# A change to a kernel

A Trainium2 kernel in raw Bass for eight cores. Each change is traced through the code before it is run; then its result is given, and at the end why.

## The inputs

From the reference program:

~~~python
kernel_name = 'mk_seq_preln_d1_jaxref_1024_8910de'
def setup_inputs(seed: int = 0):
    np.random.seed(seed)
    _w = jnp.asarray
    def _L0_attn_setup():
        import math
        import jax, jax.numpy as jnp
        import numpy as np
        N_HEADS = 16
        D_EMBED = 1024
        key = jax.random.key(seed)
        ks = jax.random.split(key, 5)
        b, l, d = (2, 2048, D_EMBED)
        return {'x': jax.random.normal(ks[0], (b, l, d), dtype=jnp.float32), 'w_in': jax.random.normal(ks[1], (3 * d, d), dtype=jnp.float32) * 0.02, 'b_in': jax.random.normal(ks[2], (3 * d,), dtype=jnp.float32) * 0.02, 'w_out': jax.random.normal(ks[3], (d, d), dtype=jnp.float32) * 0.02, 'b_out': jax.random.normal(ks[4], (d,), dtype=jnp.float32) * 0.02}
    _L0_attn_in = _L0_attn_setup()
    def _L0_ffn_setup():
        import jax, jax.numpy as jnp
        import numpy as np
        DIM = 1024
        def _reference_tuple_inner(x, W_r, W_k, W_v, mu_r, mu_k):
            B, T, C = x.shape
            x_prev = jnp.concatenate([jnp.zeros((B, 1, C), x.dtype), x[:, :-1, :]], axis=1)
            xr = mu_r * x + (1.0 - mu_r) * x_prev
            xk = mu_k * x + (1.0 - mu_k) * x_prev
            r = jax.nn.sigmoid(jnp.einsum('btc,dc->btd', xr, W_r))
            k = jnp.einsum('btc,dc->btd', xk, W_k)
            k_act = jnp.square(jax.nn.relu(k))
            out = r * jnp.einsum('btc,dc->btd', k_act, W_v)
            new_state = x[:, -1, :]
            return (out, new_state)
        key = jax.random.key(seed)
        ks = jax.random.split(key, 6)
        B, T, C = (8, 2048, DIM)
        x = jax.random.normal(ks[0], (B, T, C), dtype=jnp.float32)
        s = 1.0 / np.sqrt(C)
        W_r = jax.random.uniform(ks[1], (C, C), jnp.float32, -s, s)
        W_k = jax.random.uniform(ks[2], (C, C), jnp.float32, -s, s)
        W_v = jax.random.uniform(ks[3], (C, C), jnp.float32, -s, s)
        mu_r = jax.random.uniform(ks[4], (C,), jnp.float32)
        mu_k = jax.random.uniform(ks[5], (C,), jnp.float32)
        return {'x': x, 'W_r': W_r, 'W_k': W_k, 'W_v': W_v, 'mu_r': mu_r, 'mu_k': mu_k}
    _L0_ffn_in = _L0_ffn_setup()
    _d = {
        "L0_attn_x": _L0_attn_in["x"],
        "L0_attn_w_in": _L0_attn_in["w_in"],
        "L0_attn_b_in": _L0_attn_in["b_in"],
        "L0_attn_w_out": _L0_attn_in["w_out"],
        "L0_attn_b_out": _L0_attn_in["b_out"],
        "L0_ffn_W_r": _L0_ffn_in["W_r"],
        "L0_ffn_W_k": _L0_ffn_in["W_k"],
        "L0_ffn_W_v": _L0_ffn_in["W_v"],
        "L0_ffn_mu_r": _L0_ffn_in["mu_r"],
        "L0_ffn_mu_k": _L0_ffn_in["mu_k"],
    }
    _x0 = _d["L0_attn_x"]
    _d["L0_attn_x"] = jax.random.normal(jax.random.fold_in(jax.random.key(seed), 1), (16, 2048, 1024), dtype=_x0.dtype)
    del _x0
    return _d
~~~

## The kernel

This version passes the check below. Parts that the changes do not touch are left out, as marked.

~~~python
import numpy as np
import ml_dtypes
import concourse.bass as bass
import concourse.mybir as mybir
from concourse.bass_utils import run_bass_kernel_spmd
from contextlib import ExitStack
F32 = mybir.dt.float32
BF16 = mybir.dt.bfloat16
AF = mybir.ActivationFunctionType
OP = mybir.AluOpType
NH, DH, C, T = 16, 64, 1024, 2048
NCH = 8
NSEQ = 2
NWIN = 8
BIG = 3.0e38
EPS = 1e-5
RT_HALF = 0.7071067811865476
WIDX = {m: 2 * i for i, m in enumerate(("K", "Q", "V", "O", "F", "R", "G"))}
CAST_ORDER = (4, 5, 6, 7, 0, 8, 9, 10, 12, 11, 13, 2, 3, 1)
N_DIRECT = 4
HX, HR = 2, 3
HEAD = 12
def k_slot(s, c):
    return c if s == 0 else (8 + c if c < 4 else c - 4)
def pair_no(w, d, lt):
    return 32 * w + (4 * d + lt if w < 7 else 8 * lt + d)
def pair_of(p):
    w, i = p // 32, p % 32
    return (w, i // 4, i % 4) if w < 7 else (w, i % 8, i // 8)
def window_groups(w):
    at = {i: [] for i in range(64)}
    def put(i, *item):
        at[i].append(item)
    if w == 0:
        for d in range(7):
            for b in range(4):
                put(8 * d + b, "grp", "K", 0, d + 1, b)
            put(8 * d + 4, "grp", "Q", 0, d + 1, 0)
        for d in range(8):
            put(56 + d, "grp", "Q", 1, d, 0)
        for i in range(8):
            put(7 * i + 3, "cast", CAST_ORDER[i])
        for t in range(6):
            put(0, "xl", 16 + t)
        for t in range(16):
            put(3 * t + 2, "ln1", 16 + t)
            put(3 * t + 4, "norm", "ln1", 16 + t)
            if t + 6 < 16:
                put(3 * t + 4, "xl", 22 + t)
    if w > 0:
        post_groups(put, w - 1, 2 if w == 4 else 0)
        if w < 7 and w != 4:
            for d in range(8):
                put(54 + d, "grp", "Q", w + 1, d, 0)
        if w == 1:
            for i in range(5):
                put((14, 22, 30, 38, 44)[i], "cast", CAST_ORDER[8 + i])
            put(0, "hT", HR, 1, 1, w)
            put(8, "hT", 0, 1, 0, w)
            for c in range(4):
                put((8, 9, 18, 19)[c], "grp", "K", 1, c, 1)
                put(20 + c, "grp", "K", 1, c, 0)
            put(26, "hT", 0, 0, 2, w)
        elif w == 2:
            put(24, "cast", CAST_ORDER[13])
            put(0, "hT", HR, 1, 3, w)
            put(8, "hT", 1, 1, 2, w)
            for c in range(4):
                put((8, 9, 18, 19)[c], "grp", "K", 1, c, 3)
                put(20 + c, "grp", "K", 1, c, 2)
            put(26, "hT", 1, 0, 3, w)
        elif w == 3:
            put(8, "hT", 0, 1, 0, w)
        elif w == 4:
            put(0, "hT", HX, 1, 2, w)
            put(0, "hT", HR, 1, 3, w)
            put(8, "hT", 1, 1, 1, w)
            for i, (c, b) in zip((8, 9) + tuple(range(18, 32)),
                                 [(c, b) for b in (2, 3, 0, 1) for c in range(4, 8)]):
                put(i, "grp", "K", 1, c, b)
            for d in range(8):
                put(56 + d, "grp", "Q", 5, d, 0)
        elif w in (5, 6):
            put(8, "hT", (w - 1) % 2, 1, w - 3, w)
# ... lines 85 to 87 left out
    else:
        last_block(put)
    return at
def last_block(put):
    for half in range(2):
        for lt in range(4):
            put(18 + 4 * half + lt, "grp", "V", 7, half, lt)
    for lt in range(3):
        put((20, 36, 52)[lt], "alpha", 7, lt)
        put((36, 38, 53)[lt], "vmul", 7, lt)
    for lt in range(4):
        put((50, 51, 53, 54)[lt], "xload", 7, lt)
    for lt in range(3):
        for half in range(2):
            put(54 + 2 * lt + half, "grp", "O", 7, half, lt)
        put(57 + 2 * lt, "ln2", 7, lt)
        if lt < 2:
            put(59 + 2 * lt, "norm", "ln2", 7, lt)
    put(62, "mixk", 7, 0)
def last_stages(add):
    add(("norm", "ln2", 7, 2))
    add(("alpha", 7, 3))
    add(("vmul", 7, 3))
    add(("mixr", 7, 0))
    add(("mixk", 7, 2))
    add(("mixk", 7, 1))
    for half in range(2):
        add(("grp", "O", 7, half, 3))
    add(("grp", "R", 7, 0, 0))
    add(("ln2", 7, 3))
    add(("norm", "ln2", 7, 3))
    add(("mixr", 7, 1))
    add(("mixr", 7, 2))
    add(("mixk", 7, 3))
    add(("mixr", 7, 3))
    add(("grp", "R", 7, 1, 0))
    for part in range(2):
        for c in range(8):
            add(("grp", "F", 7, c, part))
    for lt in range(1, 4):
        for half in range(2):
            add(("grp", "R", 7, half, lt))
    for half in range(2):
        for lt in range(4):
            add(("grp", "G", 7, half, lt))
def post_groups(put, w, late):
    put(1, "alpha", w)
    for half in range(2):
        for lt in range(4):
            put(4 * half + lt, "grp", "V", w, half, lt)
    for lt in range(4):
        for half in range(2):
            put(10 + 2 * lt + half, "grp", "O", w, half, lt)
        put(12 + 2 * lt, "ln2", w, lt)
        put(14 + 2 * lt, "norm", "ln2", w, lt)
    turn = {0: 20, 1: 20, 3: 24}.get(w, 18)
    for lt in range(4):
        put(max(turn, 15 + 2 * lt), "mixk", w, lt)
    if w == 6:
        late = -1
    for lt in range(4):
        put(27 + late + 2 * lt, "mixr", w, lt)
    for c in range(8):
        put(30 + late + c, "grp", "F", w, c, 0)
    for half in range(2):
        for lt in range(4):
            r_at = 38 + lt if half == 0 else (46, 47, 49, 51)[lt]
            g_at = 42 + lt if half == 0 else (48, 50, 52, 53)[lt]
            put(r_at + late, "grp", "R", w, half, lt)
            put(g_at + late, "grp", "G", w, half, lt)
            put(g_at + late + (1 if w == 6 and half == 1 else 3), "store", w, half, lt)
def build_order():
    order = [("xl", n) for n in range(HEAD)]
    pend = []
    def add(item):
        if item[0] == "grp":
            while pend:
                order.append(("ev",) + pend.pop(0))
            order.append(item)
            pend.append(item[1:])
        else:
            order.append(item)
    for n in range(18):
        if n < 16:
            order.append(("ln1", n))
        if 1 <= n < 17:
            order.append(("norm", "ln1", n - 1))
            if n - 1 + HEAD < 16:
                order.append(("xl", n - 1 + HEAD))
        if n >= 2:
            order.append(("turn", n - 2))
            for at, g in ((5, ("K", 0, 0, 0)), (7, ("Q", 0, 0, 0)), (9, ("K", 0, 0, 1)),
                          (12, ("K", 0, 0, 2)), (15, ("K", 0, 0, 3))):
                if n - 2 == at:
                    add(("grp",) + g)
    for w in range(NWIN):
        at = window_groups(w)
        for i in range(64):
            p, mh = 32 * w + i // 2, i % 2
            order.append(("score", p, mh))
            while pend:
                order.append(("ev",) + pend.pop(0))
            order.append(("rowb", p, mh))
            if mh == 0 and p > 0:
                order.append(("exp", 2 * p - 1))
            if mh == 1:
                order.append(("exp", 2 * p))
            if w > 0 and not any(item[0] == "grp" for item in at[i]):
                order.append(("fill", p))
            for item in at[i]:
                add(item)
    while pend:
        order.append(("ev",) + pend.pop(0))
    order.append(("exp", 511))
    last_stages(add)
    while pend:
        order.append(("ev",) + pend.pop(0))
    return order
IN_ROWS = {("R", 1): 3, ("F", 0): 4, ("F", 1): 5, ("G", 0): 6}
def row_place(r):
    if r < 64:
        return r % 3
    return (3, 1, 2, 0)[r % 4] if r < 496 else (1, 2, 0)[(r - 496) % 3]
def row_of(loc):
    i = (3, row_place(509), row_place(510), row_place(511))[loc - 3]
    return i, max(r for r in range(512) if row_place(r) == i)
def group_weight(kind, a, b, c):
    if kind in ("K", "Q"):
        return WIDX[kind] + b // 4
    if kind == "F":
        return WIDX[kind] + b // 4
    return WIDX[kind] + b
def group_block(kind, a, b, c):
    if kind == "K":
        return (a, c)
    return (a // 4, a % 4)
def plan():
    order = build_order()
    gno, wslot, loads = {}, {}, []
    slots = [[None, -1], [None, -1], [None, -1]]
    hbuf = {(0, b): [b, 0] for b in range(4)}
# ... lines 229 to 231 left out
    mixwait = {}
    for item in order:
        if item[0] == "grp":
            g = len(gno)
            gno[item[1:]] = g
            q = group_weight(*item[1:])
            hit = [i for i in range(3) if slots[i][0] == q]
            if item[2] == 7 and (item[1], group_weight(*item[1:]) % 2) in IN_ROWS:
                i = IN_ROWS[item[1], group_weight(*item[1:]) % 2]
                if all(ld[1] != i for ld in loads):
                    loads.append((q, i, -1))
            elif hit:
                i = hit[0]
            else:
                i = min(range(3), key=lambda j: slots[j][1])
                loads.append((q, i, slots[i][1]))
                slots[i][0] = q
            if i < 3:
                slots[i][1] = g
            n_in_slot = sum(1 for ld in loads if ld[1] == i)
            wslot[item[1:]] = (i, n_in_slot)
            if item[1] in ("K", "Q", "V"):
# ... lines 254 to 272 left out
    by_group = {}
    at_row = {i: n for n, (q, i, g) in enumerate(loads) if i >= 3}
    for n, (q, i, g) in enumerate(loads):
        if g >= 0:
            by_group.setdefault(g, []).append(n)
    g = -1
    for item in order:
        out.append(item)
        if item == ("ln1", 9):
            out.append(("wload", 0))
        if item == ("ln1", 12):
            out.append(("wload", 1))
        if item == ("score", 2, 0):
# ... lines 286 to 288 left out
        if item == ("vmul", 7, 3):
            out.append(("wload", at_row[4]))
            out.append(("wload", at_row[5]))
        if item == ("norm", "ln2", 7, 3):
            out.append(("wload", at_row[6]))
            out.append(("wload", len(loads) - 1))
        if item[0] == "grp":
            g += 1
            for n in by_group.get(g, []):
                if n < len(loads) - 1:
                    out.append(("wload", n))
    return out, gno, wslot, loads, hwait, hready, mixwait
def build_program():
    nc = bass.Bass("TRN2", target_bir_lowering=False)
    x_in = nc.dram_tensor("x_in", [NSEQ, T, C], F32, kind="ExternalInput")
    wpk = nc.dram_tensor("wpk", [14, 128, 4096], F32, kind="ExternalInput")
    cols_in = nc.dram_tensor("cols_in", [128, 48], F32, kind="ExternalInput")
    ident_in = nc.dram_tensor("ident_in", [128, 128], BF16, kind="ExternalInput")
    out_tm = nc.dram_tensor("out_tm", [NSEQ, T, C], F32, kind="ExternalOutput")
    hscr = nc.dram_tensor("hscr", [NSEQ, T, C], BF16, kind="Internal")
    wscr = nc.dram_tensor("wscr", [14, 128, 4096], BF16, kind="Internal")
    bscr = nc.dram_tensor("bscr", [3, 2048], BF16, kind="Internal")
    ctx = ExitStack()
    A = ctx.enter_context
    def sb(name, cols, dt):
        return A(nc.sbuf_tensor(name, [128, cols], dt))
    kb = sb("kb", 12 * 2048, BF16)
    qb = sb("qb", 9 * 512, BF16)
    srow = sb("srow", 3 * 2048, F32)
    wbuf = sb("wbuf", 3 * 4096, BF16)
    hts = [sb("hT0", 4096, BF16), sb("hT1", 4096, BF16), sb("xkT", 4096, BF16), sb("xrT", 4096, BF16)]
    xkT, xrT = hts[HX], hts[HR]
# ... lines 321 to 328 left out
    opb = sb("opb", 4 * 512, BF16)
    ident = sb("ident", 128, BF16)
    bias3 = sb("bias3", 2048, BF16)
    ones3 = sb("ones3", 128, BF16)
# ... lines 333 to 338 left out
    rz = sb("rz", 64, F32)
    alpha = sb("alpha", 128, F32)
    nm = sb("nm", 8, F32)
    st = sb("st", 4 * 12, F32)
    mv = sb("mv", 4 * 2, F32)
    rs_t = sb("rs_t", 4 * 4, F32)
    half_neg = sb("half_neg", 1, F32)
    sg = [A(nc.psum_tensor("sg%d" % i, [128, 1024], F32)) for i in range(3)]
    pacc = [A(nc.psum_tensor("pacc%d" % i, [128, 512], F32)) for i in range(2)]
    order, gno, wslot, loads, hwait, hready, mixwait = plan()
    def sem(name):
        return A(nc.semaphore(name))
    s_const = sem("cols_loaded")
    s_bpart = sem("bias_part")
    s_bst = sem("bias_stored")
    s_bias = sem("bias_loaded")
    s_w0 = [sem("w_first%d" % i) for i in range(2)]
    s_turn = sem("tile_turned")
    s_tv = sem("turned_out_dve")
    s_ta = sem("turned_out_act")
    s_d7 = sem("last_diff_made")
    s_m7 = sem("last_scaled_made")
# ... lines 361 to 375 left out
    BF = [sem("bank_free0"), sem("bank_free1")]
# ... lines 377 to 394 left out
    s_fin = sem("sum_made")
    s_ini = sem("init_made")
    block = A(nc.Block())
    def ev(g):
        return BF[g % 2], g // 2 + 1
    norm_no, tr_cnt, st_cnt = {}, {}, {}
    ntr, nst = [0] * 4, [0] * 8
    hb_free, tr_of, st_of = {}, {}, {}
    for item in order:
        if item[0] in ("ln1", "ln2"):
            n = len(norm_no)
            norm_no[item] = n
            hb_free[n] = ntr[n % 4]
            if item[0] == "ln2":
                ntr[n % 4] += 1
                tr_of[n] = ntr[n % 4]
            if item[0] == "ln1" and item[1] >= 8:
                nst[n % 8] += 1
                st_of[n] = nst[n % 8]
    x_cnt, xs_n = {}, [0] * 6
    for item in order:
        if item[0] == "xl":
            if item[1] < 16:
                x_cnt[item] = (item[1] % HEAD, item[1] // HEAD + 1)
# ... lines 419 to 422 left out
        elif item[0] == "xload":
            xs_n[2 + item[2]] += 1
            x_cnt[item] = (2 + item[2], xs_n[2 + item[2]])
    n_direct = [sum(1 for ld in loads[:N_DIRECT] if ld[1] == i) for i in range(7)]
    def ln1_x(n):
        i, cnt = x_cnt[("xl", n)]
        return (head_x[i], s_head[i], 16 * cnt) if n < 16 else (xs[i][:, :], s_x[i], 16 * cnt)
    def row_buf(i):
        return x_ln[:, :] if i == 3 else srow[:, i * 2048:(i + 1) * 2048]
    def w_place(loc):
        return wbuf[:, loc * 4096:(loc + 1) * 4096] if loc < 3 else row_buf(row_of(loc)[0]).bitcast(BF16)
    def w_cols(label, m):
        o = (label[2] % 4) * 1024 + m * 128
        return w_place(wslot[label][0])[:, o:o + 128]
    def w_rows(label, m):
        return w_place(wslot[label][0])[:, m * 512:(m + 1) * 512]
    def s_full(r):
        return row_buf(row_place(r))
    def s_rows(r, mh):
        return s_full(r)[:, mh * 1024:(mh + 1) * 1024]
    row_free, last_row = {}, {}
    for r in range(512):
        row_free[r] = last_row.get(row_place(r), -1)
        last_row[row_place(r)] = r
    def turned(n):
        return sg[n % 3][:, 0:512].bitcast(BF16)
    def hb_tile(n):
        if 8 <= n < 32:
            return kb[:, 16384 + (n % 8) * 1024:16384 + (n % 8 + 1) * 1024]
        return hb[:, (n % 4) * 1024:(n % 4 + 1) * 1024]
    def tb(i):
        return tmp[:, i * 512:(i + 1) * 512]
    def tr(w, k):
        return tb(k % 4) if w < 6 else tb((k + 2) % 4)
    def h2(hf, lt, shift):
        o = 16 + lt * 128 + shift
        return h2T.rearrange("p (m c) -> p m c", m=8)[:, 4 * hf:4 * hf + 4, o:o + 128]
    def tile3(t, hf, lt):
        return t.rearrange("p (m c) -> p m c", m=8)[:, 4 * hf:4 * hf + 4, lt * 128:(lt + 1) * 128]
    def v7(k):
        return kb[:, 4 * 2048 + k * 1024:4 * 2048 + (k + 1) * 1024].bitcast(F32)
    def last_t(hf):
        return v7(3 + 4 * hf).rearrange("p (m c) -> p m c", m=4)
    def opt_of(w):
        return optT if w < 7 else hts[0]
    def f_cols(w, part):
        return (0, 512) if w < 7 else ((0, 384) if part == 0 else (384, 512))
    def tmix(w, hf):
        t = opb[:, hf * 1024:(hf + 1) * 1024].bitcast(F32) if w < 6 else tb(2 + hf)
        return t.rearrange("p (m c) -> p m c", m=4)
    def ob(w, k):
        return tb(k % 4) if w < 6 else tb(k % 2)
    def mu3(o, hf):
        return cols[:, o + 4 * hf:o + 4 * hf + 4].unsqueeze(2).to_broadcast([128, 4, 128])
    def fvt(i):
        return fv[:, i * 512:(i + 1) * 512]
    @block.tensor
    def _(e):
        done = 0
        for item in order:
            kind = item[0]
            if kind == "fill":
                w, d, lt = pair_of(item[1])
                e.wait_ge(*ev(done - 2))
                for m in range(6):
                    e.matmul(pacc[done % 2][:, :], ident[:, :], kb[:, k_slot(w // 4, d) * 2048:k_slot(w // 4, d) * 2048 + 512],
                             start=True, stop=True)
            elif kind == "score":
                _, p, mh = item
                w, d, lt = pair_of(p)
                if lt == 0:
                    need = [gno[("K", w // 4, d, 2 * mh)], gno[("K", w // 4, d, 2 * mh + 1)], gno[("Q", w, d, 0)]]
                    for g in need:
                        e.wait_ge(*ev(g))
                n = 2 * p + mh
                if n > 0:
                    e.wait_ge(s_row, 2 * n - 1)
                qo = ((8 * w + d) % 9) * 512 + lt * 128
                ko = k_slot(w // 4, d) * 2048 + mh * 1024
                for h in range(2):
                    for ab in range(2):
                        r0 = ab * 64
                        mm = e.matmul(sg[(2 * n + ab) % 3][:, h * 512:(h + 1) * 512],
                                      qb[r0:r0 + 64, qo:qo + 128],
                                      kb[r0:r0 + 64, ko + h * 512:ko + (h + 1) * 512],
                                      start=True, stop=True, tile_position=(r0, 0))
                        if h == 1:
                            mm.then_inc(s_sc, 1)
            elif kind == "turn":
                n = item[1]
                if n == 0:
                    e.wait_ge(s_const, 32)
                e.wait_ge(s_norm, n + 1)
                if n >= 3:
                    k = n - 3
                    e.wait_ge(s_ta if k % 2 else s_tv, k // 2 + 1)
                for m in range(8):
                    mm = e.transpose(turned(n)[:, m * 128:(m + 1) * 128],
                                     hb_tile(n)[:, m * 128:(m + 1) * 128], ident[:, :])
                mm.then_inc(s_turn, 1)
            elif kind == "grp":
                label = item[1:]
                what, a, b, c = label
                g = gno[label]
                done = g + 1
                i, n = wslot[label]
                if g < 5:
                    e.wait_ge(s_w0[i], 16)
                elif n <= n_direct[i]:
                    e.wait_ge(s_wd[i], 16 * n)
                else:
                    e.wait_ge(s_w[i], 16 * (n - n_direct[i]))
                if what in ("K", "Q", "V"):
                    buf, nh = hready[label]
                    if nh == 0:
                        e.wait_ge(s_tv, 2 * buf + 2)
                        e.wait_ge(s_ta, 2 * buf + 2)
                    else:
                        e.wait_ge(s_hT[buf], 16 * nh)
# ... lines 542 to 555 left out
                if g >= 2:
                    e.wait_ge(*ev(g - 2))
                f0, f1 = f_cols(a, c) if what == "F" else (0, 512)
                po = pacc[g % 2][:, 0:f1 - f0]
                if what in ("V", "O"):
                    if g == gno[("V", 0, 0, 0)]:
                        e.wait_ge(s_bias, 16)
                        e.wait_ge(s_ini, 3)
                    bc = (0 if what == "V" else 1024) + b * 512
                    e.matmul(po, ones3[0:3, :], bias3[0:3, bc:bc + 512], start=True, stop=False)
                for m in range(8):
                    if what in ("K", "Q"):
# ... lines 568 to 576 left out
    def _(e):
        for item in order:
            kind = item[0]
            if kind in ("score", "rowb"):
                _, p, mh = item
                n = 2 * p + mh
                for ab in ((0,) if kind == "score" else (1,)):
                    r = 2 * p + ab
                    e.wait_ge(s_sc, 2 * n + ab + 1)
                    col = nm[:, (r % 4) * 2 + mh:(r % 4) * 2 + mh + 1]
                    src = sg[(2 * n + ab) % 3][:, :]
                    if mh == 0:
                        if row_free[r] >= 0:
                            e.wait_ge(s_exp, row_free[r] + 1)
# ... lines 591 to 594 left out
                    else:
                        e.wait_ge(s_row, 4 * p + ab + 1)
                        e.tensor_scalar(s_rows(r, 1), src, 1.0, nm[:, (r % 4) * 2:(r % 4) * 2 + 1],
                                        op0=OP.mult, op1=OP.min, accum_out=col).then_inc(s_row, 1)
            elif kind in ("ln1", "ln2"):
                n = norm_no[item]
                j = n % 4
                if kind == "ln1":
                    src, sem_x, cnt = ln1_x(item[1])
                    e.wait_ge(sem_x, cnt)
                else:
# ... lines 606 to 608 left out
                    else:
                        e.wait_ge(*ev(gno[("O", w, 0, lt)]))
                        e.wait_ge(*ev(gno[("O", w, 1, lt)]))
                    src = xr_[lt]
                if n >= 4:
# ... lines 614 to 617 left out
                e.bn_aggr(mv[:, 2 * j:2 * j + 2], st[:, j * 12:(j + 1) * 12]).then_inc(s_mv, 1)
            elif kind == "turn" and item[1] % 2 == 0:
                n = item[1]
                e.wait_ge(s_turn, n + 1)
                e.tensor_copy(hts[n // 4].rearrange("p (m c) -> p m c", m=8)[:, :, (n % 4) * 128:(n % 4 + 1) * 128],
                              turned(n).rearrange("p (m c) -> p m c", m=8)).then_inc(s_tv, 1)
            elif kind == "mixk" and item[1] == 7 and item[2] >= 2:
                _, w, lt = item
# ... lines 626 to 651 left out
            elif kind == "vmul" and item[2] == 3:
                e.wait_ge(s_al, 22)
                for half in range(2):
                    e.wait_ge(*ev(gno[("V", 7, half, 3)]))
                    if half == 0:
                        for j in range(4):
                            e.wait_ge(s_opt[j], 32 * 8 if j < 3 else 32 * 7)
                    al = alpha[:, 64 + 48 + 8 * half:64 + 48 + 8 * half + 8]
                    t3 = v7(4 * half + 3).rearrange("p (h d) -> p h d", h=8)
                    o3 = opb[:, (2 + half) * 512:(3 + half) * 512].rearrange("p (h d) -> p h d", h=8)
                    e.tensor_tensor(o3, t3, al.unsqueeze(2).to_broadcast([128, 8, 64]), op=OP.mult).then_inc(s_vp7, 1)
            elif kind == "alpha" and item[1] == 7:
                lt = item[2]
                e.wait_ge(s_exp, 448 + 16 * (lt + 1))
# ... lines 666 to 669 left out
                e.wait_ge(s_al, 14 + 2 * lt + 1)
                e.tensor_tensor(alpha[:, zo:zo + 16], zb[:, zo:zo + 16], rz[:, 16 * lt:16 * lt + 16],
                                op=OP.mult).then_inc(s_al, 1)
            elif kind == "alpha":
                w = item[1]
                e.wait_ge(s_exp, 64 * (w + 1))
                if w >= 2:
                    e.wait_ge(s_vp, 8 * (w - 1))
                z = zb[:, (w % 2) * 64:(w % 2) * 64 + 64]
                e.reciprocal(rz[:, :], z).then_inc(s_al, 1)
                e.wait_ge(s_al, 2 * w + 1)
                e.tensor_tensor(alpha[:, (w % 2) * 64:(w % 2) * 64 + 64], z, rz[:, :],
                                op=OP.mult).then_inc(s_al, 1)
            elif kind == "ev":
                label = item[1:]
                what, a, b, c = label
                g = gno[label]
                if what == "O" and a == 7 and c == 3:
                    e.wait_ge(s_x[x_cnt[("xload", a, c)][0]], 16 * x_cnt[("xload", a, c)][1])
                    e.wait_ge(s_grp, g + 1)
                    xh = xr_[c][:, b * 512:(b + 1) * 512]
                    e.tensor_tensor(xh, pacc[g % 2][:, :], xh, op=OP.add).then_inc(BF[g % 2], 1)
                elif what == "G" and a == 7:
                    k = 4 * b + c
                    e.wait_ge(*ev(gno[("R", a, b, c)]))
                    e.wait_ge(s_grp, g + 1)
                    e.scalar_tensor_tensor(v7(k), v7(k), 1.0, pacc[g % 2][:, :],
                                           op0=OP.add, op1=OP.mult).then_inc(BF[g % 2], 1)
                    e.wait_ge(*ev(g))
                    xh = xr_[c][:, b * 512:(b + 1) * 512]
                    e.tensor_tensor(xh, v7(k), xh, op=OP.add).then_inc(s_fin7, 1)
    @block.scalar
    def _(e):
        e.wait_ge(s_const, 32)
        e.wait_ge(s_ini, 2)
        for item in order:
            kind = item[0]
            if kind == "exp":
                r = item[1]
                p, ab = r // 2, r % 2
                w, d, lt = pair_of(p)
                e.wait_ge(s_row, 4 * p + 3 + ab)
                zc = (w % 2) * 64 + lt * 16 + 2 * d + ab
                e.activation(s_full(r), s_full(r), AF.Exp,
                             bias=nm[:, (r % 4) * 2 + 1:(r % 4) * 2 + 2], scale=-1.0,
                             accum_out=zb[:, zc:zc + 1]).then_inc(s_exp, 1)
            elif kind == "turn" and item[1] % 2 == 1:
                n = item[1]
                e.wait_ge(s_turn, n + 1)
                e.activation(hts[n // 4].rearrange("p (m c) -> p m c", m=8)[:, :, (n % 4) * 128:(n % 4 + 1) * 128],
                             turned(n).rearrange("p (m c) -> p m c", m=8), AF.Copy).then_inc(s_ta, 1)
            elif kind == "norm":
                n = norm_no[item[1:]]
                j = n % 4
                src = ln1_x(item[2])[0] if item[1] == "ln1" else xr_[item[3]]
                if 4 <= n < 8:
                    e.wait_ge(s_turn, n - 3)
                elif 16 <= n < 24:
                    e.wait_ge(s_turn, n - 7)
                    e.wait_ge(s_hst[n % 8], 16 * st_of[n - 8])
                elif 24 <= n < 32:
                    e.wait_ge(s_hst[n % 8], 16 * st_of[n - 8])
                elif n >= 36:
                    e.wait_ge(s_tr[j], 16 * hb_free[n])
                e.wait_ge(s_rstd, 3 * n + 3)
                e.activation(hb_tile(n), src[:, :], AF.Identity,
                             bias=rs_t[:, 4 * j + 2:4 * j + 3], scale=rs_t[:, 4 * j + 1:4 * j + 2]).then_inc(s_norm, 1)
            elif kind == "ev":
                label = item[1:]
                what, a, b, c = label
                g = gno[label]
                if what == "K":
# ... lines 742 to 747 left out
                    o = k_slot(a, b) * 2048 + c * 512
                    e.activation(kb[:, o:o + 512], pacc[g % 2][:, :], AF.Identity,
                                 bias=cols[:, b:b + 1]).then_inc(BF[g % 2], 1)
                elif what == "Q":
# ... lines 752 to 754 left out
                    e.wait_ge(s_grp, g + 1)
                    e.activation(qb[:, (n % 9) * 512:(n % 9 + 1) * 512], pacc[g % 2][:, :], AF.Identity,
                                 bias=bq8[:, b:b + 1], scale=-0.125).then_inc(BF[g % 2], 1)
                elif what == "V":
# ... lines 759 to 765 left out
                    e.wait_ge(s_grp, g + 1)
                    e.activation(tb(k % 4) if a < 7 else v7(k), pacc[g % 2][:, :], AF.Copy).then_inc(BF[g % 2], 1)
                elif what == "O" and (a < 7 or c < 3):
                    k = 2 * c + b
# ... lines 770 to 777 left out
                    e.wait_ge(s_grp, g + 1)
                    e.activation(ob(a, k), pacc[g % 2][:, :], AF.Copy).then_inc(BF[g % 2], 1)
                elif what == "F":
                    k = 8 * c + b
                    if k < 4 and a < 6:
                        e.wait_ge(s_oa, 8 * a + k + 5)
                    elif k < 2:
                        e.wait_ge(s_oa, 8 * (a + 1) if a < 7 else 62)
                    else:
                        e.wait_ge(s_ka, 8 * a + k - (3 if a < 6 else 1))
                    e.wait_ge(s_grp, g + 1)
                    f0, f1 = f_cols(a, c)
                    e.activation(ob(a, k)[:, 0:f1 - f0], pacc[g % 2][:, 0:f1 - f0], AF.Relu,
                                 scale=RT_HALF).then_inc(BF[g % 2], 1)
                elif what == "G" and a < 7:
                    n = 8 * a + 4 * b + c
                    if n >= 2:
                        e.wait_ge(s_gu, n - 1)
                    e.wait_ge(s_grp, g + 1)
                    e.activation(fvt(n % 2), pacc[g % 2][:, :], AF.Copy).then_inc(BF[g % 2], 1)
                elif what == "R":
                    k = 4 * b + c
                    if a == 7 and c < 3:
                        e.wait_ge(s_vp, 62)
                    elif a == 7:
                        e.wait_ge(s_xr7, 4)
                    elif k >= 4:
                        e.wait_ge(s_fin, 8 * a + k - 3)
                    elif a < 6:
                        e.wait_ge(s_ka, 8 * a + k + 5)
                    else:
                        if k < 2:
                            e.wait_ge(s_xr, 8 * (a + 1))
                        e.wait_ge(s_ka, 8 * (a + 1))
                    e.wait_ge(s_grp, g + 1)
                    e.activation(tr(a, k) if a < 7 else v7(k), pacc[g % 2][:, :], AF.Tanh, scale=0.5).then_inc(BF[g % 2], 1)
    @block.gpsimd
    def _(e):
        for n in range(2):
            q, i, g = loads[n]
            e.dma_start(wbuf[:, i * 4096:i * 4096 + 1024], wpk[q, :, 0:1024]).then_inc(s_w0[i], 16)
        e.memset(half_neg[:, :], -0.5).then_inc(s_ini, 1)
        e.memset(bass.AP(h2T, 15, [[8 * 528, 128], [528, 8]]), 0.0).then_inc(s_prev, 1)
        e.wait_ge(s_const, 32)
        e.tensor_scalar(bq8[:, :], cols[:, 8:16], -0.125, None, op0=OP.mult).then_inc(s_ini, 1)
        for item in order:
            kind = item[0]
            if item == ("xl", 22):
                e.memset(ones3[:, :], 1.0).then_inc(s_ini, 1)
                rest = cols[:, 32:48]
                for i in range(3):
                    part = bpart[:, 16 * i:16 * (i + 1)]
                    e.tensor_copy(part, rest).then_inc(s_bpart, 1)
                    e.wait_ge(s_bpart, 2 * i + 1)
                    if i < 2:
                        left = brest[:, 16 * i:16 * (i + 1)]
                        e.tensor_tensor(left, rest, part, op=OP.subtract).then_inc(s_bpart, 1)
                        e.wait_ge(s_bpart, 2 * i + 2)
                        rest = left
            if kind == "wload" and item[1] < 2:
                q, i, g = loads[item[1]]
                e.dma_start(wbuf[:, i * 4096 + 1024:(i + 1) * 4096], wpk[q, :, 1024:4096]).then_inc(s_wd[i], 16)
            elif kind == "wload" and item[1] < N_DIRECT:
                q, i, g = loads[item[1]]
                if g >= 0:
                    e.wait_ge(s_grp, g + 1)
                e.dma_start(wbuf[:, i * 4096:(i + 1) * 4096], wpk[q, :, :]).then_inc(s_wd[i], 16)
            elif kind == "cast":
                q = item[1]
                e.dma_start(wscr[q, :, :], wpk[q, :, :]).then_inc(s_cast[q], 16)
            elif kind in ("ln1", "ln2"):
                n = norm_no[item]
                j = n % 4
                if n == 0:
                    e.wait_ge(s_ini, 2)
                if n >= 4:
                    e.wait_ge(s_norm, n - 3)
                e.wait_ge(s_mv, n + 1)
                e.tensor_scalar(rs_t[:, 4 * j:4 * j + 1], mv[:, 2 * j + 1:2 * j + 2], float(EPS), None,
                                op0=OP.add).then_inc(s_rstd, 1)
                e.wait_ge(s_rstd, 3 * n + 1)
                e.tensor_tensor(rs_t[:, 4 * j + 1:4 * j + 2], rs_t[:, 4 * j:4 * j + 1], half_neg[:, :],
                                op=OP.pow).then_inc(s_rstd, 1)
                e.wait_ge(s_rstd, 3 * n + 2)
                e.tensor_scalar(rs_t[:, 4 * j + 2:4 * j + 3], mv[:, 2 * j:2 * j + 1], rs_t[:, 4 * j + 1:4 * j + 2], -1.0,
                                op0=OP.mult, op1=OP.mult).then_inc(s_rstd, 1)
            elif kind == "vmul" and item[2] < 3:
                _, w, lt = item
                e.wait_ge(s_al, 14 + 2 * lt + 2)
                for half in range(2):
                    k, n = 4 * half + lt, 56 + 2 * lt + half
                    e.wait_ge(*ev(gno[("V", 7, half, lt)]))
                    if lt < 2:
                        e.wait_ge(s_opt[n % 4], 32 * 7)
                    else:
                        e.wait_ge(s_opt[0], 32 * 7 + 16 * (half + 1))
                    al = alpha[:, 64 + 16 * lt + 8 * half:64 + 16 * lt + 8 * half + 8]
                    t3 = v7(k).rearrange("p (h d) -> p h d", h=8)
                    o3 = opb[:, (n % 4) * 512:(n % 4 + 1) * 512].rearrange("p (h d) -> p h d", h=8)
# ... lines 877 to 909 left out
            elif kind == "mixr" and (item[1] < 7 or item[2] < 2):
# ... lines 911 to 923 left out
                if lt == 3:
# ... lines 925 to 928 left out
                    else:
                        e.tensor_copy(first, bass.AP(h2T, 527, [[8 * 528, 128], [528, 8]])).then_inc(s_prev, 1)
            elif kind == "ev":
                label = item[1:]
                what, a, b, c = label
                g = gno[label]
                if what == "V" and a < 7:
                    k = 4 * b + c
                    if k == 0:
                        e.wait_ge(s_al, 2 * a + 2)
                        if a > 0:
                            e.wait_ge(s_xr, 8 * a)
                    e.wait_ge(*ev(g))
                    n = 8 * a + k
                    if n >= 4:
                        pn = n - 4
                        e.wait_ge(s_opt[pn % 4], 16 * (2 * (pn // 8) + (pn % 8) // 4 + 1))
                    al = alpha[:, (a % 2) * 64 + c * 16 + 8 * b:(a % 2) * 64 + c * 16 + 8 * b + 8]
                    t3 = tb(k % 4).rearrange("p (h d) -> p h d", h=8)
                    o3 = opb[:, (n % 4) * 512:(n % 4 + 1) * 512].rearrange("p (h d) -> p h d", h=8)
                    e.tensor_tensor(o3, t3, al.unsqueeze(2).to_broadcast([128, 8, 64]),
                                    op=OP.mult).then_inc(s_vp, 1)
                elif what == "O" and (a < 7 or c < 3):
                    if b == 0:
                        e.wait_ge(s_x[x_cnt[("xload", a, c)][0]], 16 * x_cnt[("xload", a, c)][1])
                    e.wait_ge(*ev(g))
                    xh = xr_[c][:, b * 512:(b + 1) * 512]
                    e.tensor_tensor(xh, ob(a, 2 * c + b), xh, op=OP.add).then_inc(s_oa, 1)
                elif what == "F":
                    e.wait_ge(*ev(g))
                    if b == 0 and c == 0:
                        e.wait_ge(s_grp, gno[("O", a, 1, 3) if a < 7 else ("G", 6, 1, 3)] + 1)
# ... lines 961 to 963 left out
                elif what == "G" and a < 7:
                    k = 4 * b + c
                    e.wait_ge(*ev(gno[("R", a, b, c)]))
                    e.wait_ge(*ev(g))
                    xh = xr_[c][:, b * 512:(b + 1) * 512]
                    n = 8 * a + k
# ... lines 970 to 975 left out
    def _(e):
        e.dma_start(cols[:, :], cols_in[:, :]).then_inc(s_const, 16)
        e.dma_start(ident[:, :], ident_in[:, :]).then_inc(s_const, 16)
        for item in order:
            kind = item[0]
            if kind == "xl":
                n = item[1]
                i, cnt = x_cnt[item]
# ... lines 984 to 1002 left out
            elif kind == "wload" and item[1] >= N_DIRECT:
                q, i, g = loads[item[1]]
                e.wait_ge(s_cast[q], 16)
                if i >= 3:
# ... lines 1007 to 1009 left out
                e.dma_start(w_place(i), wscr[q, :, :]).then_inc(s_w[i], 16)
            elif kind == "norm" and item[1] == "ln1":
                n = item[2]
                s, t = n // 16, n % 16
# ... lines 1014 to 1018 left out
            elif kind == "hT":
                _, buf, s, b, _w = item
                g, cnt = hwait[item]
                for j in range(4):
                    n = norm_no[("ln1", 16 * s + 4 * b + j)]
                    e.wait_ge(s_hst[n % 8], 16 * st_of[n])
                e.wait_ge(s_grp, g + 1)
                e.dma_start_transpose(hts[buf].rearrange("p (m c) -> p m c", m=8)[:, :, :],
                                      hscr[s, b * 512:(b + 1) * 512, :]).then_inc(s_hT[buf], 16)
            elif kind == "norm":
                _, _l, w, lt = item
                n = norm_no[item[1:]]
# ... lines 1031 to 1081 left out
def _halves(MT):
    return [MT[:, h * 512:(h + 1) * 512].reshape(8, 128, 512).transpose(1, 0, 2).reshape(128, 4096)
            for h in range(2)]
# ... lines 1085 to 1093 left out
    wpk = np.empty((14, 128, 4096), np.float32)
# ... lines 1095 to 1106 left out
    return dict(wpk=wpk, cols_in=cols, ident_in=np.eye(128, dtype=ml_dtypes.bfloat16))
def kernel(**inputs):
    x = np.asarray(inputs["L0_attn_x"], np.float32)
    shared = _host_prep(inputs)
    nc = build_program()
    in_maps = []
    for core in range(8):
        m = dict(shared)
        m["x_in"] = np.ascontiguousarray(x[core * NSEQ:(core + 1) * NSEQ])
        in_maps.append(m)
    res = run_bass_kernel_spmd(nc, in_maps, core_ids=list(range(8)))
    return np.concatenate([r["out_tm"] for r in res.results], axis=0).astype(np.float32)
# ... lines 1119 to 1122 left out
~~~

## The check

Each version is built for the chip and then run in the instruction-level simulator with its race detector on. The run must end, and the outputs must be finite and agree with the reference within bounds. A version can fail by a data race, a semaphore race, a deadlock, NaN or inf, wrong values, a read of memory that it has not written, or a refusal by the build. The simulator fills memory that was never written with NaN and refuses most reads of bytes that still belong to an earlier tile.

## Change 1, to the kernel above

~~~diff
--- before.py
+++ after.py
@@ -40,7 +40,7 @@
             put(56 + d, "grp", "Q", 1, d, 0)
         for i in range(8):
             put(7 * i + 3, "cast", CAST_ORDER[i])
-        for t in range(6):
+        for t in range(2, 6):
             put(0, "xl", 16 + t)
         for t in range(16):
             put(3 * t + 2, "ln1", 16 + t)
@@ -167,24 +167,31 @@
             pend.append(item[1:])
         else:
             order.append(item)
-    for n in range(18):
+    for n in range(19):
         if n < 16:
             order.append(("ln1", n))
         if 1 <= n < 17:
             order.append(("norm", "ln1", n - 1))
             if n - 1 + HEAD < 16:
                 order.append(("xl", n - 1 + HEAD))
-        if n >= 2:
-            order.append(("turn", n - 2))
+            if n - 1 in (7, 8):
+                order.append(("xl", n + 8))
+        if n >= 3:
+            if n == 3:
+                order.append(("warm", 12))
+            order.append(("turn", n - 3))
+            order.append(("warm", 6))
             for at, g in ((5, ("K", 0, 0, 0)), (7, ("Q", 0, 0, 0)), (9, ("K", 0, 0, 1)),
-                          (12, ("K", 0, 0, 2)), (15, ("K", 0, 0, 3))):
-                if n - 2 == at:
+                          (12, ("K", 0, 0, 2))):
+                if n - 3 == at:
                     add(("grp",) + g)
     for w in range(NWIN):
         at = window_groups(w)
         for i in range(64):
             p, mh = 32 * w + i // 2, i % 2
             order.append(("score", p, mh))
+            if p == 0 and mh == 0:
+                add(("grp", "K", 0, 0, 3))
             while pend:
                 order.append(("ev",) + pend.pop(0))
             order.append(("rowb", p, mh))
@@ -487,6 +494,13 @@
                 for m in range(6):
                     e.matmul(pacc[done % 2][:, :], ident[:, :], kb[:, k_slot(w // 4, d) * 2048:k_slot(w // 4, d) * 2048 + 512],
                              start=True, stop=True)
+            elif kind == "warm":
+                if done == 0:
+                    e.wait_ge(s_const, 32)
+                elif done >= 2:
+                    e.wait_ge(*ev(done - 2))
+                for m in range(item[1]):
+                    e.matmul(pacc[done % 2][:, 0:128], ident[:, :], ident[:, :], start=True, stop=True)
             elif kind == "score":
                 _, p, mh = item
                 w, d, lt = pair_of(p)
@@ -497,6 +511,9 @@
                 n = 2 * p + mh
                 if n > 0:
                     e.wait_ge(s_row, 2 * n - 1)
+                else:
+                    e.wait_ge(s_ta, 8)
+                    e.wait_ge(s_tv, 8)
                 qo = ((8 * w + d) % 9) * 512 + lt * 128
                 ko = k_slot(w // 4, d) * 2048 + mh * 1024
                 for h in range(2):
@@ -700,6 +717,8 @@
                     e.tensor_tensor(xh, v7(k), xh, op=OP.add).then_inc(s_fin7, 1)
     @block.scalar
     def _(e):
+        e.wait_ge(s_ini, 1)
+        e.activation(alpha[:, 0:1], half_neg[:, :], AF.Identity)
         e.wait_ge(s_const, 32)
         e.wait_ge(s_ini, 2)
         for item in order:
@@ -813,9 +832,6 @@
                     e.activation(tr(a, k) if a < 7 else v7(k), pacc[g % 2][:, :], AF.Tanh, scale=0.5).then_inc(BF[g % 2], 1)
     @block.gpsimd
     def _(e):
-        for n in range(2):
-            q, i, g = loads[n]
-            e.dma_start(wbuf[:, i * 4096:i * 4096 + 1024], wpk[q, :, 0:1024]).then_inc(s_w0[i], 16)
         e.memset(half_neg[:, :], -0.5).then_inc(s_ini, 1)
         e.memset(bass.AP(h2T, 15, [[8 * 528, 128], [528, 8]]), 0.0).then_inc(s_prev, 1)
         e.wait_ge(s_const, 32)
@@ -834,6 +850,9 @@
                         e.tensor_tensor(left, rest, part, op=OP.subtract).then_inc(s_bpart, 1)
                         e.wait_ge(s_bpart, 2 * i + 2)
                         rest = left
+            if item in (("norm", "ln1", 0), ("norm", "ln1", 2)):
+                q, i, g = loads[item[2] // 2]
+                e.dma_start(wbuf[:, i * 4096:i * 4096 + 1024], wpk[q, :, 0:1024]).then_inc(s_w0[i], 16)
             if kind == "wload" and item[1] < 2:
                 q, i, g = loads[item[1]]
                 e.dma_start(wbuf[:, i * 4096 + 1024:(i + 1) * 4096], wpk[q, :, 1024:4096]).then_inc(s_wd[i], 16)
~~~

### Trace

1. The hunks, in order.
 - window_groups(0): `for t in range(2, 6)` leaves xl 18..21 at position 0; xl 16 and 17 leave it.
 - build_order: loop to 19, turn one step later (n-3), new items `("warm", 12)` and `("warm", 6)`, xl 16 and 17 after norm 7 and norm 8, K(0,0,3) moved behind score (0,0).
 - PE: a "warm" branch writes pacc[done % 2][:, 0:128] from ident.
 - PE score: for n == 0, waits on s_ta 8 and s_tv 8.
 - ACT: a wait on s_ini 1 and an Identity from half_neg into alpha[:, 0:1].
 - GpSimd: the two first weight DMAs leave the program head and go to norm 0 and norm 2.

2. Loop bounds. At n=3 comes turn 0, at n=18 turn 15; ln1 ends at n=15 and norm 15 falls at n=16. All 16 turns remain. Group order stays K000=0, Q000=1, K001=2, K002=3, K003=4, so gno, banks and the `g < 5` choice of s_w0 keep their numbers. K003 uses weight 0+0//4=0, slot 0, columns 0:1024, which the first partial DMA fills.

3. Does moving the turn close a cycle? First trips: ACT norm 4 at n=5 waits s_turn 1, and turn 0 is at n=3; turn 0 needs s_norm 1 from n=1. Norm 7 at n=8 waits s_turn 4; turn 3 is at n=6, needing s_norm 4 and the DVE evacuation of turn 0, which sits on DVE at n=3. GpSimd ln1 n waits s_norm n-3, a norm placed earlier. Last trip: turn 15 needs s_norm 16 and the evacuation of turn 12 on DVE at n=15. Every printed wait points backwards in `order`.

4. Do the groups wait for turns already issued? K000 follows turn 5 and needs tiles 0..3; K001 follows turn 9 and needs 4..7; K002 follows turn 12 and needs 8..11 (s_tv 6, s_ta 6; turn 11 is on ACT at n=14). K003 needs 12..15 and now follows all turns. Each count is reachable.

5. Warm matmuls and the pacc banks. With done=0, pacc[0] is written after `e.wait_ge(s_const, 32)`, so both constant DMAs including ident have landed; group 0 has not been issued. With done=1 (after K000) the bank is pacc[1], which no group has used, so the missing wait exposes no reader. With done=2 it is pacc[0], which ACT reads in ev K000; `e.wait_ge(*ev(done - 2))` is BF[0] >= 1. With done=3: pacc[1], BF[1] >= 1, the Q000 read. With done=4: pacc[0], BF[0] >= 2, the K001 read. The following group writes the same bank on the same engine, and the Trainium skill's TensorE page has matmuls complete in program order. No reader shares the bank.

6. Can those waits hang? After turn 8 PE waits for ev K000. `add` appends ev K000 just before grp Q000, at n=10, so ACT reaches it after norm 9 and turn 7. Neither needs turn 9. Ev Q000 precedes grp K001 and ev K001 precedes grp K002, so the later warms likewise wait for earlier items. Ev K002 comes only after score (0,0), but no warm waits for it: done stays 4 and the wait is ev(2).

7. Warm accumulation state: start=True and stop=True, K=128, M=128, N=128 bf16 in, fp32 PSUM out, one bank. A group of kind K starts its own accumulation in omitted lines; a preceding warm leaves only stale sums, as the printed "fill" branch leaves in the same banks later.

8. Score (0,0) without K003 in front. It writes sg[0] and sg[1], where turns 15 and 13 sat, and score (0,1) writes sg[2] and sg[0], where turn 14 sat. Previously K003 held PE on the turn evacuations. The added `e.wait_ge(s_ta, 8)` and `e.wait_ge(s_tv, 8)` count 8 odd and 8 even evacuations, so all sixteen reads of sg are finished. The same waits imply s_norm 16, so DVE's srow writes after s_sc 1 also come after all ACT norms, in case head tiles lie in srow (their allocation is omitted).

9. The new place of K003: score(0,0), ev K002, grp K003, ev K003, rowb(0,0). Score (0,0) needs K000, K001 and Q000, whose evs precede it. Score (0,1) waits for ev K002 and ev K003 through `need`; both are on ACT ahead of exp 0. K003 waits BF for group 2, already given. DVE meets score(0,0) and rowb(0,0) on s_sc 1 and 2, both incremented before K003. No loop. Group 5 then waits ev(3), also past.

10. The dummy activation. half_neg is written by the first GpSimd memset, with s_ini 1 as its increment; the later increments come from the same engine behind it. Bias is absent, as in the printed Relu and Tanh calls. alpha[:, 0:1] is next written by DVE in "alpha" w=0, after `e.wait_ge(s_exp, 64)`; those exps are later on ACT's strict FIFO. DVE overwrites columns 0:64 before anything reads them. Both operands are [128,1] fp32 in SBUF, legal for ACT.

11. The moved weight DMAs. `item[2] // 2` gives loads[0] for norm 0 and loads[1] for norm 2, each once. GpSimd arrives there after ln1 1 and ln1 3, which depend on s_mv and s_ini, not on any group. PE waits `s_w0[i]` 16 at K000 and Q000. The wload remainder after ln1 9 and ln1 12 writes columns 1024:4096, separate bytes and the separate semaphore s_wd. The first-loaded weights have no earlier slot owner.

12. Early xl 16 and 17. The order 16, 17, 18.. is unchanged, so the x_cnt counts remain. Are the target bytes free after norm 7? The x destinations, whether head_x overlaps xs, and the sync waits are in omitted lines (984 to 1002 and the allocations). Formerly the sync queue reached xl 16 after the item norm 15, so an implicit order could have existed; whether an explicit wait exists cannot be read. xl 12..15 were issued at norm 0..3, so even a long wait on s_norm in xl 16 would leave the loads for norms 8..15 already issued.

13. The other engines ignore "warm": the printed branches test `kind` exactly, and the GpSimd test `item in (...)` matches only the two norm tuples. The `("xl", 22)` trigger for ones3 survives at t=0.

14. Weighing. No printed line breaks. The riskiest visible accesses are score (0,0) over the turn banks, closed by the s_ta and s_tv waits, and the warm writes into pacc, closed by `ev(done - 2)`. What remains is the early x loads, with a data race as the alternative if their buffers overlap unread head tiles without a wait. The forecast is a pass.

Verdict before the run: it passes the check (chance of passing: 81 in 100).

### Result

The version passed the check.

## Why change 1 passed

A near version failed with a data race:

~~~text
PsumBankConflict: PSUM bank conflict (core 0): PE WRITE(sg1) and the earlier Activation READ(sg1) both use PSUM bank 2, partitions 0-31, and nothing orders them: the earlier instruction is Activation instruction #27 and engine PE is only synchronized with Activation instructions through #26.
Prior Instruction I-12694 : ACT Activation out=[dt.bfloat16@xrT_set+128:[[4096, 128], [512, 8], [1, 128]]] in=[dt.bfloat16@sg1_set:[[2048, 128], [1, 1024]], 0, 1, 0] func=ActivationFunctionType.Copy  update:S[turned_out_act]++1
[cut]
~~~

From that version to this one:

~~~diff
--- before.py
+++ after.py
@@ -512,4 +512,7 @@
                 if n > 0:
                     e.wait_ge(s_row, 2 * n - 1)
+                else:
+                    e.wait_ge(s_ta, 8)
+                    e.wait_ge(s_tv, 8)
                 qo = ((8 * w + d) % 9) * 512 + lt * 128
                 ko = k_slot(w // 4, d) * 2048 + mh * 1024
~~~

The weakest place is score (0,0). It writes `sg[(2 * n + ab) % 3]`, so sg[0] and sg[1], which last held turns 15 and 13. Turn 15 makes PE wait only for the evacuation of turn 12.

In the kernel before the change, `("K", 0, 0, 3)` stood ahead of the score. Its waits `2 * buf + 2` give 8 and 8, with buf 3 inferred because `hready` is left out. The change moves that group behind the score. The three groups `need` still names, K000, Q000 and K001, cover only earlier turns.

The near version lacks `e.wait_ge(s_ta, 8)` and `e.wait_ge(s_tv, 8)`. Its message names an ACT Copy from sg1 to `xrT_set+128`. That is hts[3], tile 13 % 4 = 1, so turn 13, whose increment is s_ta 7. The PE instruction is cut, but in `order` the first PE write to sg[1] after turn 13 is the ab=1 matmul of score (0,0); turns 14 and 15 use sg[2] and sg[0], and the warm matmuls use pacc. The two waits require all eight ACT and eight DVE evacuations, which also covers turn 15 in sg[0] and turn 14 in sg[2].

The rule is the Trainium skill's on PSUM: two engines on one bank and quadrant must be ordered by semaphore. The message's bank and partitions agree with it.

On a chip. No chip run of this version is shown, and a pass in the simulator leaves that open.

The trace in hindsight. The forecast was right. Step 8 decided it: it placed turns 15 and 13 in sg[0] and sg[1], saw that K003 had supplied the ordering, and closed the risk with the two new waits. The near run confirms the turn 13 read.

Step 12 rested on left-out lines for the early `("xl", 16)` and `("xl", 17)` loads; the pass settles that doubt in the simulator only. The head-tile remark in step 8 likewise rested on an omitted allocation.

To carry over. When a group is moved behind an instruction that reuses PSUM banks, list the waits the group executed and check that the last reader of each reused bank is still waited for.
